# A change to a kernel

A Trainium2 kernel in raw Bass. Each change is traced through the code before it is run; then its result is given, and at the end why.

## The inputs

The reference program's inputs, by name, type and shape:

~~~text
x: float32 [625, 768]
src: int32 [10625]
dst: int32 [10625]
edge_type_3: int32 [10625]
edge_type_34: int32 [10625]
node_type_3: int32 [625]
L0_gnn_W_rel: float32 [34, 768, 768]
L0_gnn_W_root: float32 [768, 768]
L0_gnn_b_rgcn: float32 [768]
L0_gnn_W_gcn: float32 [768, 768]
L0_gnn_b_gcn: float32 [768]
L1_gnn_W1: float32 [768, 768]
L1_gnn_b1: float32 [768]
L1_gnn_W2: float32 [768, 768]
L1_gnn_b2: float32 [768]
L2_gnn_node_emb: float32 [3, 128]
L2_gnn_w_rel1: float32 [3, 896, 896]
L2_gnn_w_root1: float32 [896, 896]
L2_gnn_b1: float32 [896]
L2_gnn_w_rel2: float32 [3, 896, 768]
L2_gnn_w_root2: float32 [896, 768]
L2_gnn_b2: float32 [768]
L2_gnn_w_rel3: float32 [3, 768, 768]
L2_gnn_w_root3: float32 [768, 768]
L2_gnn_b3: float32 [768]
L3_gnn_W: float32 [768, 768]
L3_gnn_b: float32 [768]
~~~

## The kernel

This version passes the check below. Parts that the changes do not touch are left out, as marked.

~~~python
from collections import namedtuple
from contextlib import ExitStack
import concourse.bass as bass
from concourse import mybir
ALU = mybir.AluOpType
ACT = mybir.ActivationFunctionType
AX_X = mybir.AxisListType.X
F32 = mybir.dt.float32
F32R = mybir.dt.float32r
F16 = mybir.dt.float16
I32 = mybir.dt.int32
U16 = mybir.dt.uint16
N = 625
NT = 5
NP = N // NT
NPC = NP + 1
NC = NT * NPC
BANK = 512
PART = (NC // 4 * 2 + 2, NC - NC // 4 * 2 - 2)
LEFT = BANK - PART[0]
TILES_LEFT = BANK - 3 * NPC
NODES_LEFT = BANK - 3 * NP
E = 10625
EP = 125
EC = E // EP
SLOT = 128
LOT = 6
UNIT = 3
# ... lines 29 to 40 left out
    def sem(name):
        made.append(nc.alloc_semaphore(f"{tag}_{name}"))
        return made[-1]
# ... lines 44 to 54 left out
def row_scales(v, then, dve, inverted, rooted, count, moments, stats, var, rstd, tmp, tiles):
    at = slice(tiles[0], tiles[-1] + 1)
# ... lines 57 to 112 left out
def layer_buffers(nc, tag, ctx, width, out_width, mean, relations):
    fc = width // 128
    made = {}
    def sb(name, shape, dt):
        made[name] = ctx.enter_context(nc.sbuf_tensor(f"{tag}_{name}", shape, dt))
# ... lines 118 to 133 left out
    made["ps_g"] = ctx.enter_context(nc.psum_tensor(f"{tag}_ps_g", [128, 2, 2 * BANK], F32))
# ... lines 135 to 138 left out
def layer(nc, block, sem, buffers, index, before, tag, h, parts, a, width, out_width, bias, w_rel, relations,
# ... lines 140 to 217 left out
    def _(act):
# ... lines 219 to 252 left out
        if norm:
            for i, group in enumerate(GROUPS):
                at = slice(group[0], group[-1] + 1)
# ... lines 256 to 265 left out
    def _(dve):
        v = nc.vector
        chain = [0]
        def then(ins):
            chain[0] += 1
            ins.then_inc(step, 1)
            dve.wait_ge(step, chain[0])
# ... lines 273 to 280 left out
        def take(s, first, last, relation=None):
            for d in range(NT):
                dve.wait_ge(o_summed, s * NT + d + 1)
                ps = ps_o[0:NP, d % 2, :, 0:half]
                to = (x if into_x else h)[:, d, 0:out_width].rearrange("p (a o) -> p a o", a=2)
# ... lines 286 to 316 left out
        def normalise_group(i, group):
            at = slice(group[0], group[-1] + 1)
# ... lines 319 to 376 left out
    def _(pe):
        t = nc.tensor
        def products(s):
            for d in range(NT):
# ... lines 381 to 384 left out
                for a_half in range(2):
                    cols = slice(a_half * half, (a_half + 1) * half)
                    for f in range(fc):
# ... lines 388 to 394 left out
                        mm = t.matmul(out, g_lo[:, f, rows], w_hi[:, f, cols], start=False, stop=(f == fc - 1))
# ... lines 396 to 398 left out
        def over_edges(s):
            for f in range(fc):
# ... lines 401 to 407 left out
                for k in range(NT):
                    if not mean and f == 0 and index > 0:
                        wait_rows(k)
                    for part, rows in enumerate((h_hi, h_lo)):
                        for p in range(2):
                            at, cols = (LEFT, slice(0, PART[0])) if p == 0 else (BANK, slice(PART[0], NC))
                            mm = t.matmul(ps_g[:, buf, at:at + PART[p]], rows[:, k, f * 128:(f + 1) * 128],
# ... lines 415 to 417 left out
        if root:
            for f in range(fc):
                if f >= 2:
                    pe.wait_ge(g_ready, f - 1)
                for d in range(NT):
                    if f == 0:
                        wait_rows(d)
                    at = TILES_LEFT + column(d)
                    mm = t.transpose(ps_g[:, f % 2, at:at + NP], h[:, d, f * 128:(f + 1) * 128], ident[0:NP, 0:NP])
                mm.then_inc(g_summed, 1)
            products(0)
        if mean:
            with pe.Fori(0, relations) as r:
                pe.wait_ge(a_ready, r + 2)
                if count_rows:
                    pe.wait_ge(g_ready, step_of(r) * fc)
                    for d in range(NT):
                        for k in range(NT):
                            mm = t.matmul(ps_g[0:NP, 1, 2 * d:2 * d + 2], a[:, k, column(d):column(d) + NP], ones[:],
# ... lines 437 to 445 left out
def prepare(nc, tag, types, units, src, dst, etype, x_dram, w_root, bias, w_first, x, h, ident, slot_dst, src_index,
# ... lines 447 to 450 left out
    tiles = UNIT * units
# ... lines 452 to 463 left out
    with ExitStack() as ctx:
        def sb(name, shape, dt):
            return ctx.enter_context(nc.sbuf_tensor(f"{tag}_{name}", shape, dt))
        sem = semaphores(nc, tag, ctx)
        raw = sb("raw", [EP, 3, EC], I32)
        key = sb("key", [EP, EC], F16)
        loads = sb("loads", [EP, 2, EC], F16)
        iota = sb("iota", [SLOT, tiles], F16)
# ... lines 472 to 494 left out
        node_iota = early[:, 6 * types * EC - NP * group:6 * types * EC].rearrange("p (s t) -> p s t", t=group)
# ... lines 496 to 499 left out
        ends = sb("ends", [types, 1], F32)
# ... lines 501 to 506 left out
        tile_of = sb("tile_of", [EP, EC], F16)
        slot_of = sb("slot_of", [EP, EC], F16)
        slot_iota = sb("slot_iota", [EP, SLOT, chunk], F16)
        tile_iota = sb("tile_iota", [EP, tiles, chunk], F16)
        is_slot = sb("is_slot", [EP, SLOT, chunk], F16)
        slot_flat = sb("at_slot", [SLOT, 2 * 2 * SLOT * chunk], F16)
        tile_flat = sb("is_tile", [SLOT, 2 * tiles * chunk], F16)
        at_slot = slot_flat[0:EP].rearrange("p (b i s c) -> p b i s c", b=2, i=2, c=chunk)
        is_tile = tile_flat[0:EP].rearrange("p (b t c) -> p b t c", b=2, c=chunk)
# ... lines 516 to 521 left out
        count = sb("count", [NP, NT, units], F16)
# ... lines 523 to 553 left out
        bank = ctx.enter_context(nc.psum_tensor(f"{tag}_ps", [SLOT, 8, BANK], F32))
# ... lines 555 to 578 left out
        consts_ready = sem("consts_ready")
# ... lines 580 to 582 left out
        iotas_ready = sem("iotas_ready")
# ... lines 584 to 635 left out
        def _(sp):
# ... lines 637 to 647 left out
            for at in halves():
                sp.dma_start(rows.rearrange("(k p) f -> p k f", p=NP)[at], h[at, :, 0:width]).then_inc(rows_stored, 16)
# ... lines 650 to 665 left out
        def _(pool):
            g = nc.gpsimd
            def count_up(to, pattern, base=0, channel=0):
                g.iota(to, pattern, base=base, channel_multiplier=channel,
                       allow_small_or_imprecise_dtypes=True).then_inc(consts_ready, 1)
            def keep(to, op, pattern, fill):
                g.affine_select(out=to, in_=to, compare_op=op, fill=fill, base=0, pattern=pattern, channel_multiplier=-1)\
                    .then_inc(consts_ready, 1)
            count_up(iota[:], [[1, tiles]])
            g.memset(ones[:], 1.0).then_inc(consts_ready, 1)
            g.memset(lower[:], 1.0).then_inc(consts_ready, 1)
            g.memset(earlier[:], 1.0).then_inc(consts_ready, 1)
            g.memset(diagonal[:], 0.0).then_inc(consts_ready, 1)
            g.memset(upto[:], 1.0).then_inc(consts_ready, 1)
            pool.wait_ge(consts_ready, 6)
# ... lines 681 to 684 left out
            g.memset(ident[:], 0.0).then_inc(consts_ready, 1)
            g.memset(ones_f[:], 1.0).then_inc(consts_ready, 1)
            g.memset(empty_rows[:], 0.0).then_inc(consts_ready, 1)
            g.memset(zeros[:], 0.0).then_inc(consts_ready, 1)
# ... lines 689 to 691 left out
            pool.wait_ge(consts_ready, 17)
# ... lines 693 to 701 left out
        def _(act):
# ... lines 703 to 705 left out
            act.wait_ge(consts_ready, 1)
            s.copy(key_iota, iota[0:EP, 0:types].unsqueeze(2).broadcast_to([EP, types, EC])).then_inc(key_iota_ready, 1)
            act.wait_ge(consts_ready, 10)
            s.copy(earlier_keys, earlier[:].unsqueeze(2).broadcast_to([EC, EC, types])).then_inc(earlier_ready, 1)
            s.copy(diagonal_keys, diagonal[:].unsqueeze(2).broadcast_to([types, types, EC])).then_inc(diagonal_ready, 1)
            s.copy(slot_iota[:], iota[0:EP, 0:SLOT].unsqueeze(2).broadcast_to([EP, SLOT, chunk])).then_inc(iotas_ready, 1)
            s.copy(tile_iota[:], iota[0:EP, :].unsqueeze(2).broadcast_to([EP, tiles, chunk])).then_inc(iotas_ready, 1)
            act.wait_ge(inverted, 1)
            s.activation(rstd[:], rstd[:], ACT.Sqrt).then_inc(rooted, 1)
            act.wait_ge(consts_ready, 18)
            s.copy(ident16[:], ident[:]).then_inc(iotas_ready, 1)
# ... lines 717 to 720 left out
            for f in range(fc):
                act.wait_ge(turned, f + 1)
                s.copy(root_g[:, f, 0:4 * NP], bank[:, 2 * (f % 2), 0:4 * NP])
                s.copy(root_g[:, f, 4 * NP:N], bank[:, 2 * (f % 2) + 1, 0:NP]).then_inc(root_g_ready, 1)
            s.copy(node_iota, iota[:, 1:NP + 1].unsqueeze(2).broadcast_to([SLOT, NP, group])).then_inc(node_iota_ready, 1)
            act.wait_ge(rows_stored, 32)
            def take(n):
                act.wait_ge(o_summed, n + 1)
                s.copy(h[:, n // 2, n % 2 * half:(n % 2 + 1) * half], bank[0:NP, 4 + n % 2, 0:half]).then_inc(o_taken, 1)
            take(0)
            mid = SLOT // 2
            s.copy(rank_iotas[:, 0:mid, :],
                   rank_iota[0:NP, 0:mid].unsqueeze(2).broadcast_to([NP, mid, part_units])).then_inc(rank_iota_ready, 1)
            take(1)
            s.copy(rank_iotas[:, mid:SLOT, :],
                   rank_iota[0:NP, mid:SLOT].unsqueeze(2).broadcast_to([NP, mid, part_units])).then_inc(rank_iota_ready, 1)
# ... lines 737 to 739 left out
            s.copy(node_number[:], node_col[:].unsqueeze(2).broadcast_to([NP, NT, units])).then_inc(rank_iota_ready, 1)
# ... lines 741 to 745 left out
            s.copy(count_rows[:, 4 * NP:N], bank[0:units, 1, 0:NP]).then_inc(count_rows_ready, 1)
# ... lines 747 to 753 left out
        def _(dve):
            v = nc.vector
            chain = [0]
            def then(ins):
                chain[0] += 1
                ins.then_inc(step, 1)
                dve.wait_ge(step, chain[0])
# ... lines 761 to 788 left out
            v.tensor_scalar(behind[:], iota[0:types, 0:units], ends[:, 0:1], None, ALU.is_ge).then_inc(behind_ready, 1)
# ... lines 790 to 807 left out
            def slots_of_chunk(n):
                at = slice(n * chunk, (n + 1) * chunk)
                if n == 0:
                    dve.wait_ge(iotas_ready, 2)
# ... lines 812 to 827 left out
            v.tensor_scalar(same_type[:], type_row[:], type_col[:], None, ALU.is_equal).then_inc(same_ready, 1)
# ... lines 829 to 846 left out
            for n in range(tiles // group):
                if n >= 2:
                    dve.wait_ge(nodes_used, n - 1)
                v.tensor_tensor(is_node[:, n % 2], node_iota,
                                node_of[:, n * group:(n + 1) * group].unsqueeze(1).broadcast_to([SLOT, NP, group]),
                                ALU.is_equal).then_inc(nodes_ready, 1)
# ... lines 853 to 855 left out
            v.tensor_copy(count[:], by_tile).then_inc(count_ready, 1)
# ... lines 857 to 864 left out
            def is_rank_of(i):
                k, at = i // 2, slice(i % 2 * part_units, (i % 2 + 1) * part_units)
# ... lines 867 to 898 left out
            for b in range(2):
                at, ps = rows_of(b, 0)
                ins = v.tensor_copy(row_list[:, at, :], ps)
            ins.then_inc(list_ready, 1)
            for b in range(2):
                at, ps = rows_of(b, 1)
                ins = v.tensor_copy(row_cnt[:, at, :], ps)
            then(ins)
            for b in range(2):
                at, ps = rows_of(b, 2)
# ... lines 909 to 922 left out
        def _(pe):
# ... lines 924 to 928 left out
            def turn(f):
# ... lines 930 to 933 left out
                for d in range(NT):
                    mm = t.transpose(ps_turned(f, d), h[:, d, f * 128:(f + 1) * 128], ident[0:NP, 0:NP])
                mm.then_inc(turned, 1)
            def root(n):
# ... lines 938 to 945 left out
                for f in range(fc):
                    mm = t.matmul(out, root_g[:, f, n // 2 * NP:(n // 2 + 1) * NP], root_w[:, f, cols],
                                  start=False, stop=(f == fc - 1))
                mm.then_inc(o_summed, 1)
            def slots(n):
                pe.wait_ge(chunk_ready, n + 1)
                for c in range(chunk):
                    for i in range(2):
                        mm = t.matmul(ps_slot[:, i, 0:tiles], at_slot[:, n % 2, i, :, c], is_tile[:, n % 2, :, c],
                                      start=(n == 0 and c == 0 and i == 0),
                                      stop=(n == EC // chunk - 1 and c == chunk - 1), skip_group_check=True)
                mm.then_inc(chunk_used, 1)
            def counts(n):
                pe.wait_ge(nodes_ready, n + 1)
                for i in range(group):
                    tile = n * group + i
                    u, j = tile // UNIT, tile % UNIT
                    mm = t.matmul(ps_count[:, NT * u:NT * (u + 1)], is_node[:, n % 2, :, i], in_tile[:, :, tile],
                                  start=(j == 0), stop=(j == UNIT - 1), skip_group_check=True)
                mm.then_inc(nodes_used, 1)
            def invert(i):
                pe.wait_ge(ranks_ready, i + 1)
                k = i // 2
                for n in range(part_units):
                    u = i % 2 * part_units + n
                    mm = t.matmul(ps_row(u), is_rank[:, i % 2, :, n], load[:, k, :, :, u],
                                  start=(k == 0 and u % per_row == 0), stop=(k == NT - 1 and u in (per_row - 1, units - 1)),
                                  skip_group_check=True)
                mm.then_inc(ranks_used, 1)
            pe.wait_ge(consts_ready, 10)
            pe.wait_ge(keys_ready, 1)
            for k in range(types):
                mm = t.matmul(ps_tile[:, k, :], is_key[:, k, :], ones[0:EP, 0:2], start=True, stop=True, skip_group_check=True)
            mm.then_inc(tiles_summed, 1)
# ... lines 980 to 1025 left out
            for k in range(NT):
                mm = t.matmul(ps_distinct, ones[0:NP, 0:1], present[:, k, :], start=(k == 0), stop=(k == NT - 1),
                              skip_group_check=True)
            mm.then_inc(nodes_ranked, 1)
            pe.wait_ge(count_ready, 1)
            pe.wait_ge(iotas_ready, 3)
            pe.wait_ge(root_g_ready, fc)
            for k in range(NT):
                mm = t.matmul(ps_count_rows(k), count[:, k, :], ident16[0:NP, 0:NP], start=True, stop=True,
                              skip_group_check=True)
            mm.then_inc(counts_turned, 1)
            root(5)
            pe.wait_ge(count_rows_ready, 1)
            for k in range(NT):
                mm = t.matmul(ps_whole[:, k, :], count_rows[:, k * NP:(k + 1) * NP], same_type[:], start=True, stop=True,
                              skip_group_check=True)
            mm.then_inc(whole_summed, 1)
# ... lines 1043 to 1051 left out
            t.transpose(ps_list[0:tiles - SLOT, 1, :], flat[:, SLOT:tiles], ident[:]).then_inc(list_turned, 1)
            root(8)
            root(9)
# ... lines 1055 to 1061 stand in the diff
    fc = width // 128
    half = width // 2
    keys = second.kinds * NT * 2
    tiles2 = LOTS * keys
    room = LOTS * SLOT
# ... lines 1067 to 1073 stand in the diff
        sem = semaphores(nc, tag, ctx)
        src_now = sb("src_now", [SLOT, UNIT], I32)
        row_now = sb("row_now", [SLOT, UNIT], I32)
# ... lines 1077 to 1085 left out
        bank = ctx.enter_context(nc.psum_tensor(f"{tag}_ps", [SLOT, 8, BANK], F32))
        ps_flat = bank[:].rearrange("p b c -> p (b c)")
        ps_y = [ps_flat[:, j * width:(j + 1) * width] for j in range(UNIT)]
        ps_g = bank[:, 5:7, :]
# ... lines 1090 to 1096 stand in the diff
        zero = sb("zero", [EP, 1], F32)
# ... lines 1098 to 1105 stand in the diff
        again = sb("again", [1, 1], F32)
        slot_src2 = sb("slot_src2", [SLOT, tiles2], F16)
        slot_dst2 = sb("slot_dst2", [SLOT, tiles2], F32)
        cnt_flat = sb("cnt", [NP, keys * HALF], U16)
        cnt = cnt_flat[:].rearrange("p (k c) -> p k c", c=HALF)
# ... lines 1111 to 1118 stand in the diff
        val = sb("val", [EP, 3, EC], F32)
        node_tile = sb("node_tile", [EP, 2, EC], F32)
# ... lines 1121 to 1123 left out
        before = sb("before", [EP, keys], F32)
# ... lines 1125 to 1130 left out
        emb_count, emb_dim = second.emb.shape
# ... lines 1132 to 1152 left out
        consts_ready = sem("consts_ready")
        counted = sem("counted")
# ... lines 1155 to 1160 stand in the diff
        key_counted = sem("key_counted")
        key_copied = sem("key_copied")
        adj_stored = sem("adj_stored")
        step = sem("step")
        pass_step = sem("pass_step")
# ... lines 1166 to 1172 stand in the diff
            return nc.s_assert_within(k, 0, keys - 1, skip_runtime_bounds_check_because="two keys for each of key_units units")
        def pass_number(p):
            return nc.s_assert_within(p, 1, passes_max - 1, skip_runtime_bounds_check_because="passes_max bounds their number")
        def column_group(n):
            return nc.s_assert_within(n, 0, list_units - 1, skip_runtime_bounds_check_because="list_units bounds their number")
        def count_passes(eng):
            return eng.value_load(passes[0:1, 0:1], min_val=2, max_val=passes_max)
        def columns_again(eng):
            return eng.value_load(passes[0:1, 1:2], min_val=1, max_val=list_units)
        def keys_again(eng):
            return eng.value_load(passes[0:1, 2:3], min_val=1, max_val=keys)
        def kinds_again(eng):
            return eng.value_load(passes[0:1, 3:4], min_val=1, max_val=second.kinds)
        def tiles_again(eng):
            return eng.value_load(passes[0:1, 4:5], min_val=1, max_val=2 * NT)
        def tile_number(a):
            return nc.s_assert_within(a, 0, 2 * NT - 1, skip_runtime_bounds_check_because="two halves for each of NT tiles")
        def has_third(eng, u):
            return eng.value_load(plan[0:1, 1, bass.ds(u, 1)], min_val=0, max_val=1)
        def if_third(eng, third, body):
# ... lines 1193 to 1198 left out
        def sums_in_bank(i, tiles):
            per = per_bank(tiles)
            to = bank[:, 3 + i - 2, :] if is_spare(i) else ps_g[:, i % 2, :]
# ... lines 1202 to 1207 left out
        def _(sp):
            def load(u, first):
# ... lines 1210 to 1212 left out
                sp.dma_start(list_now[:], targets[bass.ds(u, 1), :].broadcast_to([SLOT, UNIT_COLS])).then_inc(list_loaded, 16)
# ... lines 1214 to 1225 left out
            sp.dma_start(emb_rows[:], second.emb.unsqueeze(0).broadcast_to([NP, emb_count, emb_dim])).then_inc(types_loaded, 16)
# ... lines 1227 to 1230 left out
            with sp.Fori(1, count_passes(sp)) as n:
                p = pass_number(n)
                again_keys = keys_again(sp)
                with sp.Fori(0, kinds_again(sp)) as kind:
                    with sp.Fori(0, tiles_again(sp)) as m:
                        k = key_number(2 * NT * kind + m)
                        sp.wait_ge(key_copied, keys * p + k + 2)
                        sp.dma_start(halves[bass.ds(k, 1), :, :].rearrange("a p c -> p (a c)"),
                                     cnt[:, bass.ds(k, 1), :].rearrange("p a c -> p (a c)")).then_inc(adj_stored, 16)
# ... lines 1240 to 1242 left out
        def _(pool):
# ... lines 1244 to 1246 left out
            def gather(u, n):
                nc.gpsimd.tensor_copy(src_now[:], src_index[:, bass.ds(UNIT * u, UNIT)]).then_inc(index_ready, 1)
# ... lines 1249 to 1253 left out
            def scatter(u, n, third):
                nc.gpsimd.tensor_copy(row_now[:], row_index[:, bass.ds(UNIT * u, UNIT)]).then_inc(index_ready, 1)
# ... lines 1256 to 1270 left out
            def thirds_to(u):
                return pool.value_load(plan[0:1, 2, bass.ds(u, 1)], min_val=0, max_val=units)
            def iota(to, pattern):
                nc.gpsimd.iota(to, pattern, base=0, channel_multiplier=0,
                               allow_small_or_imprecise_dtypes=True).then_inc(consts_ready, 1)
            nc.gpsimd.nop().then_inc(y_free, 1)
            nc.gpsimd.nop().then_inc(index_ready, 1)
            iota(key_iota[:], [[1, keys]])
            nc.gpsimd.memset(zero[:], 0.0).then_inc(consts_ready, 1)
            nc.gpsimd.memset(ones[:], 1.0).then_inc(consts_ready, 1)
            nc.gpsimd.memset(lower[:], 1.0).then_inc(consts_ready, 1)
            pool.wait_ge(consts_ready, 4)
# ... lines 1283 to 1292 stand in the diff
            gather(2, 3)
            scatter(0, 4, has_third(pool, 0))
            rest = pool.value_load(plan[0:1, 3, 1:2], min_val=0, max_val=units - 4)
            with pool.Fori(0, rest) as n:
# ... lines 1297 to 1300 left out
                nc.gpsimd.nop().then_inc(y_free, 1)
                scatter(u + 1, 2 * u + 6, has_third(pool, u + 1))
            rest = pool.value_load(plan[0:1, 3, 1:2], min_val=0, max_val=units - 4)
            last = nc.s_assert_within(rest, 0, units - 4, skip_runtime_bounds_check_because="units - 1 bounds their number")
            for i in range(2):
                added(last + i, has_third(pool, last + i), thirds_to(last + i))
                nc.gpsimd.nop().then_inc(y_free, 1)
# ... lines 1308 to 1310 left out
        def _(act):
            nc.scalar.preload_act_table(ACT.Copy)
            def split_e(u, j):
                if not (isinstance(u, int) and u == 0):
                    act.wait_ge(gathered[j], 16 * u)
                nc.scalar.copy(e_hi[:, j, :], e_raw[:, j, :]).then_inc(e_hi_ready, 1)
            def split_w(u, f):
                act.wait_ge(w_loaded[f], 16 * u + 16)
                nc.scalar.copy(w_hi[:, f, :], w_raw[:, f, :]).then_inc(w_hi_ready, 1)
            def copy_key(k):
                act.wait_ge(key_counted, k + 3)
                nc.scalar.copy(cnt[:, bass.ds(k, 1), :].rearrange("p a c -> p (a c)"), ps_b[0:NP, 0:HALF])\
                    .then_inc(key_copied, 1)
            def one_unit(u, key_pair=None, more=True):
                third = has_third(act, u)
                def split_g(tiles):
                    per = per_bank(tiles)
                    for f in range(0, fc, per):
                        act.wait_ge(g_summed, fc * u + f + per)
                        nc.scalar.copy(g_hi[:, f:f + per, 0:tiles * SLOT], sums_in_bank(f // per, tiles)).then_inc(g_hi_ready, per)
                        if f == 0:
                            split_w(u, fc - 1)
                if_third(act, third, split_g)
                if more:
                    for j in range(UNIT):
                        split_e(u + 1, j)
                for f in range(fc - 1 if more else 0):
                    act.wait_ge(w_used, fc * u + f + 1)
                    split_w(u + 1, f)
                    if f >= fc - 3 and key_pair is not None:
                        copy_key(key_number(2 * key_pair + f - (fc - 3)))
                def take_y(tiles):
                    act.wait_ge(w_used, fc * u + fc)
                    act.wait_ge(y_free, u + 1)
                    for j in range(tiles):
                        ins = nc.scalar.activation(y[:, j, :], ps_y[j], ACT.Copy,
                                                   scale=row_inv[:, bass.ds(UNIT * u + j, 1)])
                    ins.then_inc(y_ready, 2)
                if_third(act, third, take_y)
            for j in range(UNIT):
                split_e(0, j)
            for f in range(fc - 1):
# ... lines 1353 to 1365 stand in the diff
        def _(dve):
            v = nc.vector
            chain = [0]
            def then(ins):
# ... lines 1370 to 1376 stand in the diff
                for j in range(2, NT):
                    then(v.scalar_tensor_tensor(node_tile[:], val[:, 0:2, :], float(j * NP), node_tile[:],
                                                ALU.is_ge, ALU.add))
                then(v.scalar_tensor_tensor(loads[:, 0, :], node_tile[:, 0, :], float(-NP), val[:, 0, :], ALU.mult, ALU.add))
# ... lines 1381 to 1397 stand in the diff
                then(v.tensor_scalar(passes[:, 0:1], passes[:, 0:1], 2, None, ALU.max))
                then(v.tensor_scalar(again[:], most[:], float(room), None, ALU.is_gt))
                then(v.tensor_scalar(passes[:, 1:2], again[:], float(list_units - 1), 1.0, ALU.mult, ALU.add))
                for i, most_keys in ((2, keys), (3, second.kinds), (4, 2 * NT)):
                    then(v.tensor_scalar(passes[:, i:i + 1], again[:], float(most_keys - 1), 1.0, ALU.mult, ALU.add))
                then(v.tensor_scalar(before[:], ps_b[0:EP, 256:256 + keys], 1.0, None, ALU.subtract))
                then(v.tensor_tensor(before[:, 1:keys], before[:, 1:keys], ends[:, 0:keys - 1], ALU.subtract))
                for k in range(keys):
# ... lines 1406 to 1411 stand in the diff
                    then(v.tensor_tensor(place[:, 0:low * EC], place[:, 0:low * EC], place[:, (left - low) * EC:left * EC],
                                         ALU.add))
# ... lines 1414 to 1420 stand in the diff
                then(v.tensor_scalar(lo_i[:], pos_i[:], SLOT - 1, None, ALU.bitwise_and))
                then(v.tensor_copy(hi[:], hi_i[:]))
# ... lines 1423 to 1429 stand in the diff
                for t in range(emb_count):
                    ins = v.tensor_scalar(is_type[:, t, :], type_f[:], float(t), None, ALU.is_equal)
                then(ins)
                for t in range(emb_count):
                    for k in range(NT):
                        to = second.h[:, k, width:width + emb_dim]
                        if t == 0:
                            ins = v.tensor_scalar(to, emb_rows[:, t, :], is_type[:, t, k:k + 1], None, ALU.mult)
# ... lines 1438 to 1454 stand in the diff
                v.tensor_scalar(slot_dst2[:], ps_b[:, tiles2:2 * tiles2], 1.0, None, ALU.subtract).then_inc(lists_taken, 1)
                dve.wait_ge(lists_taken, 2 * p + 2)
                dve.sem_inc(waited, 1)
            def key_onehots(k, b, before=0):
                dve.wait_ge(key_counted, k + before + 1)
                at = slot_src2[:, bass.ds(LOTS * k, LOTS)]
                v.tensor_tensor(is_src[:, b], node_iotas[:], at.unsqueeze(1).broadcast_to([SLOT, NP, LOTS]), ALU.is_equal)
                for j in range(LOTS):
                    ins = v.tensor_scalar(is_dst[:, b, j, :], node_iota[:], slot_dst2[:, bass.ds(LOTS * k + j, 1)], None,
                                          ALU.is_equal)
                ins.then_inc(onehots_ready, 1)
            def make_pick(u):
                dve.wait_ge(list_loaded, 16 * u + 16)
                for j in range(UNIT):
                    ins = v.tensor_scalar(pick[:, j, :], list_now[:], slot_dst[:, bass.ds(UNIT * u + j, 1)], None,
                                          ALU.is_equal)
                ins.then_inc(picked, 1)
            def split_e(u, j):
                dve.wait_ge(e_hi_ready, UNIT * u + j + 1)
                v.tensor_tensor(e_lo[:, j, :], e_raw[:, j, :], e_hi[:, j, :].bitcast(F32), ALU.subtract)\
# ... lines 1475 to 1479 left out
            def one_unit(u, beside=None, more=True):
                third = has_third(dve, u)
                def split_g(tiles):
                    per = per_bank(tiles)
                    for f in range(0, fc, per):
                        dve.wait_ge(g_hi_ready, fc * u + f + per)
                        at = slice(0, tiles * SLOT)
                        v.tensor_tensor(g_lo[:, f:f + per, at], sums_in_bank(f // per, tiles),
                                        g_hi[:, f:f + per, at].bitcast(F32), ALU.subtract).then_inc(g_ready, per)
                        if f == 0:
                            split_w(u, fc - 1)
                if_third(dve, third, split_g)
                if not more:
                    return
                make_pick(u + 1)
                for j in range(UNIT):
                    split_e(u + 1, j)
                if beside is not None:
                    beside()
# ... lines 1499 to 1520 stand in the diff
            flat = adj_all[:].rearrange("p k c -> p (k c)")
            by_type = cnt.rearrange("p (t a) c -> p t (a c)", t=second.kinds)
# ... lines 1523 to 1530 left out
            with dve.Fori(1, count_passes(dve)) as n:
# ... lines 1532 to 1536 left out
                    dve.wait_ge(pass_step, PASS_STEPS * p - PASS_STEPS + done[0])
                then_again(v.tensor_scalar(rank[:], rank[:], float(room), None, ALU.subtract))
                tiles_of_edges(then_again)
# ... lines 1540 to 1546 stand in the diff
                again_keys = keys_again(dve)
                with dve.Fori(0, kinds_again(dve)) as kind:
                    with dve.Fori(0, tiles_again(dve)) as n:
                        k = key_number(2 * NT * kind + n)
                        key_onehots(k, 0, keys * p)
                        dve.wait_ge(key_counted, keys * p + k + 3)
                        for whole, i in ((half_rows, tile_number(n)), (cnt, k)):
                            at = whole[:, bass.ds(i, 1), :].rearrange("p a c -> p (a c)")
                            ins = v.tensor_tensor(at, at, ps_b[0:NP, 0:HALF], ALU.add)
                        ins.then_inc(key_copied, 1)
                dve.wait_ge(key_copied, keys * p + again_keys + 1)
                dve.sem_inc(waited, 1)
# ... lines 1559 to 1568 stand in the diff
                pe.wait_ge(key_copied, k + before + 1)
                pe.wait_ge(onehots_ready, k + before + 1)
                for j in range(LOTS):
                    mm = t.matmul(ps_b[0:NP, 0:HALF], is_src[:, b, :, j], is_dst[:, b, j, :],
                                  start=(j == 0), stop=(j == LOTS - 1), skip_group_check=True)
                mm.then_inc(key_counted, 1)
            def close_lists():
                t.matmul(ps_b[:, 0:2], zeros[:], zeros[:, 0:2], start=False, stop=True, skip_group_check=True)\
                    .then_inc(lists_summed, 1)
            def one_unit(u, key_pair=None):
                third = has_third(pe, u)
                def sums_and_products(tiles):
                    cols = tiles * SLOT
                    pe.wait_ge(picked, u + 1)
                    pe.wait_ge(e_ready, UNIT * u + UNIT)
                    per = per_bank(tiles)
                    for f in range(fc):
                        i = f // per
                        if f % per == 0 and is_spare(i):
                            pe.wait_ge(y_ready, 2 * u + 2)
                        elif f % per == 0:
                            pe.wait_ge(g_ready, fc * u + max(i - 3, 0) * per + 2)
                        sums = sums_in_bank(f // per, tiles)[:, f % per, :]
                        for j in range(UNIT):
                            for part, e in enumerate((e_hi, e_lo)):
                                mm = t.matmul(sums, e[:, j, f * 128:(f + 1) * 128], pick[:, j, 0:cols],
                                              start=(j == 0 and part == 0), stop=(j == UNIT - 1 and part == 1))
                        if f % per == per - 1:
                            mm.then_inc(g_summed, per)
                    pe.wait_ge(y_ready, 2 * u + 2)
                    for f in range(fc):
                        if f >= fc - 2 and key_pair is not None:
                            count_key(key_number(2 * key_pair + f - (fc - 2)), f - (fc - 2))
                        pe.wait_ge(g_ready, fc * u + (max(f, 3) if tiles > 2 else f) + 3)
                        pe.wait_ge(w_ready, fc * u + f + 1)
                        for j in range(tiles):
                            at = slice(j * SLOT, (j + 1) * SLOT)
                            for g, w in ((g_hi, w_hi), (g_hi, w_lo), (g_lo, w_hi)):
                                for o0, o1 in (((0, 512), (512, width)) if j % 2 == 0 else ((0, 256), (256, width))):
                                    opens = (j * width + o0) % BANK == 0
                                    mm = t.matmul(ps_y[j][:, o0:o1], g[:, f, at], w[:, f, o0:o1],
                                                  start=(f == 0 and opens and g is g_hi and w is w_hi),
# ... lines 1611 to 1637 stand in the diff
                        count_key(key_number(2 * NT * kind + n), 0, keys * p)
def gnn_kernel(nc, d, out):
    dim = d["x"].shape[1]
    wide = dim + d["L2_gnn_node_emb"].shape[1]
    types0 = d["L0_gnn_W_rel"].shape[0]
    types2 = d["L2_gnn_w_rel1"].shape[0]
    units = slots_of(types0, UNIT) // UNIT
# ... lines 1645 to 1648 left out
    with ExitStack() as ctx:
        x = ctx.enter_context(nc.sbuf_tensor("x_rows", [NP, NT, dim], F32))
        h = ctx.enter_context(nc.sbuf_tensor("h_rows", [NP, NT, wide], F32))
        ident = ctx.enter_context(nc.sbuf_tensor("ident", [128, 128], F32))
        adj_all = ctx.enter_context(nc.sbuf_tensor("adj_all", [NP, NT, NC], U16))
        dinv = ctx.enter_context(nc.sbuf_tensor("dinv", [NP, NT], F32))
        with ExitStack() as part:
            def sb(name, shape, dt):
                return part.enter_context(nc.sbuf_tensor(name, shape, dt))
# ... lines 1658 to 1661 left out
            plan = sb("s0_plan", [1, 4, units], I32)
            e_raw = sb("e_raw", [SLOT, UNIT, dim], F32)
# ... lines 1664 to 1670 left out
        parts = [ctx.enter_context(nc.sbuf_tensor(f"h_{part}", [NP, NT, wide], F32R)) for part in ("hi", "lo")]
        a = ctx.enter_context(nc.sbuf_tensor("a", [NP, NT, NC], F32R))
        sem = semaphores(nc, "layers", ctx)
# ... lines 1674 to 1677 left out
        before = (rows_split, None, 0)
        index = 0
        def next_layer(*args, **how):
            nonlocal before, index
            before = layer(nc, block, sem, buffers, index, before, *args, **how)
# ... lines 1683 to 1714 left out
~~~

## The check

Each version is built for the chip and then run in the instruction-level simulator with its race detector on. The run must end, and the outputs must be finite and agree with the reference within bounds. A version can fail by a data race, a semaphore race, a deadlock, NaN or inf, wrong values, a read of memory that it has not written, or a refusal by the build. The simulator fills memory that was never written with NaN and refuses most reads of bytes that still belong to an earlier tile.

## Change 1, to the kernel above

~~~diff
--- before.py
+++ after.py
@@ -1055,7 +1055,8 @@
 HALF = NC // 2
 LOTS = 4
 PASS_STEPS = 9
-COLUMNS = 5
+COLUMNS = 17
+LEAD = 4
 Background = namedtuple("Background", "src dst etype kinds adj adj_all ident h node_types emb")
 def add_means(nc, tag, units, w_rel, rows, sums, plan, src_index, slot_dst, row_index, row_inv, targets, e_raw, w_raw, second):
     width = rows.shape[1]
@@ -1067,7 +1068,8 @@
     passes_max = (E + room - 1) // room
     list_units = EC // COLUMNS
     key_units = keys // 2
-    assert EC % COLUMNS == 0 and list_units + key_units <= w_rel.shape[0] and 2 * tiles2 <= 256
+    lead_units = LEAD + list_units
+    assert EC % COLUMNS == 0 and lead_units + key_units < w_rel.shape[0] and 2 * tiles2 <= 256
     with ExitStack() as ctx:
         def sb(name, shape, dt):
             return ctx.enter_context(nc.sbuf_tensor(f"{tag}_{name}", shape, dt))
@@ -1090,7 +1092,7 @@
         ps_b = bank[:, 7, :]
         key_iota = sb("key_iota", [EP, keys], F32)
         slot_iota = sb("slot_iota", [EP, SLOT, COLUMNS], F16)
-        tile_iota = sb("tile_iota", [EP, tiles2], F16)
+        tile_iota = sb("tile_iota", [EP, tiles2, COLUMNS], F16)
         node_iota = sb("node_iota", [SLOT, HALF], F16)
         node_iotas = sb("node_iotas", [SLOT, NP, LOTS], F16)
         zeros = sb("zeros", [SLOT, SLOT], F16)
@@ -1098,8 +1100,10 @@
         ones = sb("ones", [EP, EP], F16)
         lower = sb("lower", [EP, EP], F16)
         hi = sb("hi", [EP, EC], F32)
+        tile_of = sb("tile_of", [EP, EC], F16)
         slot_of = sb("slot_of", [EP, EC], F16)
         loads = sb("loads", [EP, 2, EC], F32)
+        values = sb("values", [EP, 2, EC], F16)
         rank = sb("rank", [EP, EC], F32)
         over = sb("over", [EP, EC], F32)
         passes = sb("passes", [1, 5], I32)
@@ -1111,8 +1115,13 @@
         place = cnt_flat[:, 0:2 * keys * EC].bitcast(F32)
         is_key = cnt_flat[:, 2 * keys * EC:3 * keys * EC].bitcast(F16).rearrange("p (k c) -> p k c", c=EC)
         running = place.rearrange("p (k c) -> p k c", c=EC)
-        is_slot = sb("is_slot", [EP, SLOT, COLUMNS], F16)
-        is_tile = sb("is_tile", [EP, COLUMNS, 2, tiles2], F16)
+        def column_rows(slots, tiles):
+            return (slots[0:EP, 0:SLOT * COLUMNS].rearrange("p (s c) -> p s c", c=COLUMNS),
+                    tiles[0:EP, 0:2 * tiles2 * COLUMNS].rearrange("p (a t c) -> p a t c", a=2, c=COLUMNS))
+        first_rows = cnt_flat[:].bitcast(F16)
+        first_rows = column_rows(first_rows[:, 2 * tiles2 * COLUMNS:], first_rows)
+        again_slot = sb("again_slot", [EP, SLOT * COLUMNS], F16)
+        again_rows = column_rows(again_slot[:], e_raw[:].rearrange("p j f -> p (j f)").bitcast(F16))
         is_src = sb("is_src", [SLOT, 2, NP, LOTS], F16)
         is_dst = sb("is_dst", [SLOT, 2, LOTS, HALF], F16)
         raw = sb("raw", [EP, 3, EC], I32)
@@ -1155,6 +1164,8 @@
         summed = sem("summed")
         columns_ready = sem("columns_ready")
         columns_used = sem("columns_used")
+        base_ready = sem("base_ready")
+        iotas_ready = sem("iotas_ready")
         lists_summed = sem("lists_summed")
         lists_taken = sem("lists_taken")
         onehots_ready = sem("onehots_ready")
@@ -1166,7 +1177,7 @@
         def count(eng):
             return eng.value_load(plan[0:1, 3, 0:1], min_val=1, max_val=units - 1)
         def last_unit(eng):
-            return eng.value_load(plan[0:1, 3, 2:3], min_val=list_units + key_units + 1, max_val=units - 2)
+            return eng.value_load(plan[0:1, 3, 2:3], min_val=lead_units + key_units + 1, max_val=units - 2)
         def unit(u):
             return nc.s_assert_within(u, 0, units - 2, skip_runtime_bounds_check_because="units - 1 bounds their number")
         def key_number(k):
@@ -1283,10 +1294,7 @@
             nc.gpsimd.affine_select(out=lower[:], in_=lower[:], compare_op=ALU.is_gt, fill=0.0, base=0,
                                     pattern=[[1, EP]], channel_multiplier=-1).then_inc(consts_ready, 1)
             nc.gpsimd.memset(zeros[:], 0.0).then_inc(consts_ready, 1)
-            iota(slot_iota[:], [[1, SLOT], [0, COLUMNS]])
-            iota(tile_iota[:], [[1, tiles2]])
             iota(node_iota[:], [[1, HALF]])
-            iota(node_iotas[:], [[1, NP], [0, LOTS]])
             pool.wait_ge(e_ready, UNIT)
             gather(1, 2)
             pool.wait_ge(e_ready, 2 * UNIT)
@@ -1353,13 +1361,20 @@
                 split_w(0, f)
             nc.scalar.nop().then_inc(y_ready, 2)
             nc.scalar.nop().then_inc(key_copied, 1)
-            with act.Fori(0, list_units) as n:
+            with act.Fori(0, LEAD) as n:
+                one_unit(unit(n))
+            act.wait_ge(consts_ready, 7)
+            for to, count_to, times in ((slot_iota, SLOT, COLUMNS), (tile_iota, tiles2, COLUMNS), (node_iotas, NP, LOTS)):
+                at = to.shape[0]
+                nc.scalar.copy(to[:], node_iota[0:at, 0:count_to].unsqueeze(2).broadcast_to([at, count_to, times]))\
+                    .then_inc(iotas_ready, 1)
+            with act.Fori(LEAD, lead_units) as n:
                 one_unit(unit(n))
             with act.Fori(0, key_units) as n:
-                one_unit(unit(n + list_units), n)
+                one_unit(unit(n + lead_units), n)
             act.wait_ge(key_copied, keys + 1)
             nc.scalar.dma_start(second.adj.rearrange("k a p c -> p (k a) c"), cnt).then_inc(adj_stored, 16)
-            with act.Fori(list_units + key_units, last_unit(act)) as n:
+            with act.Fori(lead_units + key_units, last_unit(act)) as n:
                 one_unit(unit(n))
             one_unit(unit(last_unit(act)), more=False)
         @block.vector
@@ -1370,7 +1385,8 @@
                 chain[0] += 1
                 ins.then_inc(step, 1)
                 dve.wait_ge(step, chain[0])
-            def positions():
+            ends = running[:, :, EC - 1]
+            def keys_of_edges():
                 dve.wait_ge(edges_loaded, 48)
                 then(v.tensor_copy(val[:], raw[:]))
                 then(v.tensor_scalar(node_tile[:], val[:, 0:2, :], float(NP), None, ALU.is_ge))
@@ -1381,17 +1397,18 @@
                 then(v.tensor_tensor(loads[:, 1, :], node_tile[:, 1, :], val[:, 1, :], ALU.add))
                 then(v.tensor_scalar(upper[:], loads[:, 1, :], float(HALF), None, ALU.is_ge))
                 then(v.scalar_tensor_tensor(loads[:, 1, :], upper[:], float(-HALF), loads[:, 1, :], ALU.mult, ALU.add))
-                then(v.tensor_scalar(loads[:], loads[:], 1.0, None, ALU.add))
+                then(v.tensor_scalar(values[:], loads[:], 1.0, None, ALU.add))
                 then(v.scalar_tensor_tensor(key[:], val[:, 2, :], float(NT), node_tile[:, 0, :], ALU.mult, ALU.add))
                 then(v.scalar_tensor_tensor(key[:], key[:], 2.0, upper[:], ALU.mult, ALU.add))
                 dve.wait_ge(consts_ready, 5)
                 then(v.tensor_tensor(is_key, key_iota[:].unsqueeze(2).broadcast_to([EP, keys, EC]),
                                      key[:].unsqueeze(1).broadcast_to([EP, keys, EC]), ALU.is_equal))
+            def running_counts():
                 then(v.tensor_tensor_scan(place, is_key.rearrange("p k c -> p (k c)"),
                                           zero[:].broadcast_to([EP, keys * EC]), 0.0, ALU.add, ALU.add))
-                ends = running[:, :, EC - 1]
                 then(v.tensor_copy(part_cnt[:, 0:1], ends[:, 0:1]))
                 v.tensor_tensor(part_cnt[:, 1:keys], ends[:, 1:keys], ends[:, 0:keys - 1], ALU.subtract).then_inc(counted, 1)
+            def places_by_key():
                 dve.wait_ge(summed, 1)
                 then(v.tensor_reduce(most[:], ps_b[0:1, 256 + keys:256 + 2 * keys], AX_X, ALU.max))
                 then(v.tensor_scalar(passes[:, 0:1], most[:], 1.0 / room, (room - 1) / (2 * room), ALU.mult, ALU.add))
@@ -1406,6 +1423,7 @@
                     ins = v.scalar_tensor_tensor(running[:, k, :], running[:, k, :], before[:, k:k + 1], is_key[:, k, :],
                                                  ALU.add, ALU.mult)
                 then(ins)
+            def places():
                 left = keys
                 while left > 1:
                     low = left // 2
@@ -1414,7 +1432,7 @@
                     left -= low
                 then(v.tensor_copy(rank[:], place[:, 0:EC]))
                 tiles_of_edges(then)
-                dve.wait_ge(consts_ready, 10)
+                embeddings()
             def tiles_of_edges(then):
                 then(v.tensor_copy(pos_i[:], rank[:]))
                 then(v.tensor_scalar(hi_i[:], pos_i[:], 7, None, ALU.logical_shift_right))
@@ -1423,7 +1441,7 @@
                 then(v.tensor_copy(slot_of[:], lo_i[:]))
                 then(v.tensor_scalar(over[:], hi[:], float(LOTS), float(tiles2), ALU.is_ge, ALU.mult))
                 then(v.scalar_tensor_tensor(over[:], key[:], float(LOTS), over[:], ALU.mult, ALU.add))
-                then(v.tensor_tensor(hi[:], hi[:], over[:], ALU.add))
+                then(v.tensor_tensor(tile_of[:], hi[:], over[:], ALU.add))
             def embeddings():
                 dve.wait_ge(types_loaded, 32)
                 then(v.tensor_copy(type_f[:], type_i[:]))
@@ -1438,17 +1456,22 @@
                         else:
                             ins = v.scalar_tensor_tensor(to, emb_rows[:, t, :], is_type[:, t, k:k + 1], to, ALU.mult, ALU.add)
                     then(ins)
-            def columns(n, before=0):
+            def columns(n, before=0, where=first_rows):
+                is_slot, is_tile = where
                 dve.wait_ge(columns_used, n + before + 1)
                 at = bass.ds(COLUMNS * n, COLUMNS)
-                v.tensor_tensor(is_slot[:], slot_iota[:], slot_of[:, at].unsqueeze(1).broadcast_to([EP, SLOT, COLUMNS]),
+                v.tensor_tensor(is_tile[:, 0], tile_iota[:], tile_of[:, at].unsqueeze(1).broadcast_to([EP, tiles2, COLUMNS]),
+                                ALU.is_equal).then_inc(base_ready, 1)
+                v.tensor_tensor(is_slot, slot_iota[:], slot_of[:, at].unsqueeze(1).broadcast_to([EP, SLOT, COLUMNS]),
                                 ALU.is_equal)
-                for c in range(COLUMNS):
-                    col = bass.ds(COLUMNS * n + c, 1)
-                    for i in range(2):
-                        ins = v.tensor_scalar(is_tile[:, c, i, :], tile_iota[:], hi[:, col], loads[:, i, col],
-                                              ALU.is_equal, ALU.mult)
-                ins.then_inc(columns_ready, 1)
+                dve.wait_ge(base_ready, 2 * n + 2 * before + 1)
+                v.tensor_tensor(is_tile[:, 1], is_tile[:, 0],
+                                values[:, 1, at].unsqueeze(1).broadcast_to([EP, tiles2, COLUMNS]), ALU.mult)\
+                    .then_inc(base_ready, 1)
+                dve.wait_ge(base_ready, 2 * n + 2 * before + 2)
+                v.tensor_tensor(is_tile[:, 0], is_tile[:, 0],
+                                values[:, 0, at].unsqueeze(1).broadcast_to([EP, tiles2, COLUMNS]), ALU.mult)\
+                    .then_inc(columns_ready, 1)
             def take_lists(p):
                 dve.wait_ge(lists_summed, p + 1)
                 v.tensor_scalar(slot_src2[:], ps_b[:, 0:tiles2], 1.0, None, ALU.subtract).then_inc(lists_taken, 1)
@@ -1499,22 +1522,23 @@
                 for f in range(fc - 1):
                     split_w(u + 1, f)
             v.engine_nop().then_inc(g_ready, 2)
-            positions()
-            embeddings()
             make_pick(0)
             for j in range(UNIT):
                 split_e(0, j)
             for f in range(fc - 1):
                 split_w(0, f)
+            for n, beside in enumerate((keys_of_edges, running_counts, places_by_key, places)):
+                one_unit(n, beside)
+            dve.wait_ge(iotas_ready, 3)
             with dve.Fori(0, list_units) as n:
-                one_unit(unit(n), lambda: columns(n))
+                one_unit(unit(n + LEAD), lambda: columns(n))
             take_lists(0)
             with dve.Fori(0, key_units) as n:
                 def pair():
                     for b in range(2):
                         key_onehots(key_number(2 * n + b), b)
-                one_unit(unit(n + list_units), pair)
-            with dve.Fori(list_units + key_units, last_unit(dve)) as n:
+                one_unit(unit(n + lead_units), pair)
+            with dve.Fori(lead_units + key_units, last_unit(dve)) as n:
                 one_unit(unit(n))
             one_unit(unit(last_unit(dve)), more=False)
             adj_all = second.adj_all
@@ -1540,7 +1564,7 @@
                 assert done[0] == PASS_STEPS
                 dve.sem_inc(waited, 1)
                 with dve.Fori(0, columns_again(dve)) as n:
-                    columns(column_group(n), list_units * p)
+                    columns(column_group(n), list_units * p, again_rows)
                 take_lists(p)
                 dve.wait_ge(adj_stored, 16 * keys * p - 16 * keys + 16)
                 dve.sem_inc(waited, 1)
@@ -1559,10 +1583,11 @@
         @block.tensor
         def _(pe):
             t = nc.tensor
-            def columns(n, before=0):
+            def columns(n, before=0, where=first_rows):
+                is_slot, is_tile = where
                 pe.wait_ge(columns_ready, n + before + 1)
                 for c in range(COLUMNS):
-                    mm = t.matmul(ps_b[:, 0:2 * tiles2], is_slot[:, :, c], is_tile[:, c, :, :].rearrange("p a t -> p (a t)"),
+                    mm = t.matmul(ps_b[:, 0:2 * tiles2], is_slot[:, :, c], is_tile[:, :, :, c],
                                   start=False, stop=False, skip_group_check=True)
                 mm.then_inc(columns_used, 1)
             def count_key(k, b, before=0):
@@ -1611,27 +1636,31 @@
                                                   stop=(f == fc - 1 and g is g_lo), skip_group_check=True)
                         mm.then_inc(w_used, 1)
                 if_third(pe, third, sums_and_products)
+            t.nop().then_inc(columns_used, 1)
+            t.nop().then_inc(key_counted, 2)
+            with pe.Fori(0, 2) as n:
+                one_unit(unit(n))
             pe.wait_ge(consts_ready, 6)
             pe.wait_ge(counted, 1)
             t.matmul(ps_b[0:EP, 256:256 + keys], lower[:], part_cnt[:], start=True, stop=True, skip_group_check=True)
             t.matmul(ps_b[0:EP, 256 + keys:256 + 2 * keys], ones[:], part_cnt[:], start=False, stop=True,
                      skip_group_check=True).then_inc(summed, 1)
-            t.nop().then_inc(columns_used, 1)
-            t.nop().then_inc(key_counted, 2)
+            with pe.Fori(2, LEAD) as n:
+                one_unit(unit(n))
             with pe.Fori(0, list_units) as n:
-                one_unit(unit(n))
+                one_unit(unit(n + LEAD))
                 columns(n)
             close_lists()
             with pe.Fori(0, key_units) as n:
-                one_unit(unit(n + list_units), n)
-            with pe.Fori(list_units + key_units, count(pe)) as n:
+                one_unit(unit(n + lead_units), n)
+            with pe.Fori(lead_units + key_units, count(pe)) as n:
                 one_unit(unit(n))
             with pe.Fori(1, count_passes(pe)) as n:
                 p = pass_number(n)
                 pe.wait_ge(key_copied, keys * p + 1)
                 t.matmul(ps_b[:, 0:2], zeros[:], zeros[:, 0:2], start=True, stop=False, skip_group_check=True)
                 with pe.Fori(0, columns_again(pe)) as n:
-                    columns(column_group(n), list_units * p)
+                    columns(column_group(n), list_units * p, again_rows)
                 close_lists()
                 with pe.Fori(0, kinds_again(pe)) as kind:
                     with pe.Fori(0, tiles_again(pe)) as n:
~~~

### Trace

1. Hunks in order.
- Constants: COLUMNS 5 to 17, LEAD = 4.
- `lead_units` and a new assert.
- `tile_iota` grows to [EP, tiles2, 17].
- `tile_of` F16 and `values` F16 are added.
- `is_slot`/`is_tile` become views: `first_rows` over `cnt_flat`, `again_rows` over `again_slot` and `e_raw`.
- Semaphores `base_ready` and `iotas_ready` are added.
- `last_unit` min_val changes.
- Pool loses three iotas.
- ACT gets a LEAD loop and three broadcast copies.
- DVE: `positions` is split in four, the result of `tiles_of_edges` moves to `tile_of`, `columns` is rewritten, and the four parts run beside units 0 to 3.
- PE: two units run before the `lower`/`ones` matmuls, two after, with shifted indices and strided `is_tile` operands.

2. Sizes. EC = 125-row split of 10625 = 85, and 85 % 17 = 0, so list_units = 5. The split (0,256),(256,width) on PE caps width at 768, and the three `ps_y` slices fit that. keys = 10 * kinds, and `2 * tiles2 <= 256` gives keys <= 32. With keys = 30, tiles2 = 120, is_tile takes 2*120*17 = 4080 F16 and is_slot 128*17 = 2176, together 6256 of 30*315 = 9450. With keys = 20 the sum is 2720 + 2176 = 4896 of 6300. `e_raw` gives 3*768*2 = 4608 F16 against 4080. The views fit for two or three kinds; kinds itself is in no printed line.

3. Space. At keys = 30, in bytes: slot_iota +3072, tile_iota +3840, tile_of +170, values +340, again_slot +4352, old is_slot -1280, old is_tile -2400. That nets about 8 KB. The total is not formable from the printed lines, so this stays a small open risk.

4. Constants. Do the waits still meet their counts? Pool increments: key_iota 1, zero 2, ones 3, lower 4, the select 5, zeros 6, node_iota 7. ACT waits 7, DVE 5, PE 6; the old wait for 10 is removed. The ACT copies read `node_iota[0:at, 0:count_to]` with counts 128, tiles2 and 125, all below 315, and integers there are exact in F16. DVE waits `iotas_ready` 3 before `columns`, and ACT had waited for node_iota, so the DVE read of node_iota is ordered too.

5. Deadlock in the lead. PE runs units 0 and 1, then waits `counted` 1. Unit 1 on PE needs `w_ready` for unit 1, which DVE issues after `keys_of_edges` beside unit 0; that needs edges_loaded and consts 5, neither behind PE unit 1 in the printed lines. DVE unit 1 does make_pick(2), split_e(2), then `running_counts`, which increments `counted`. PE then issues the sums and `summed`, and unit 2. DVE's unit 2 first takes g from PE's unit 2, then waits `summed` 1, already issued ahead. Unit 3 runs `places`. ACT does units 0 to 3, then the copies, which block nobody before DVE's wait. The chain advances.

6. PSUM bank 7. The `lower` matmul has start=True and covers 125 partitions, so all four quadrants' bits in the bank clear; the `ones` matmul at 256+keys is start=False and overwrites. DVE reads them beside unit 2. PE's first `columns` write comes after unit 4 and `columns_ready` 1, which DVE issues after those reads. Columns 0:2*tiles2 have clear bits, so the first write overwrites. No collision follows.

7. Aliasing in pass 0. Could `first_rows` overwrite live `place` or `is_key`? The last reader is `then(v.tensor_copy(rank[:], place[:, 0:EC]))`, waited on `step`, before unit 4. At the other end ACT's copy_key writes `cnt` only after key_counted 3, a PE matmul behind every column matmul in order. Ordered at both ends.

8. `columns` by hand. n=0: waits columns_used 1 (the nop), base_ready 1 after the equality, 2 after the first product, columns_ready 1 on the third. n=2: waits columns_used 3, base_ready 5, 6. n=4: columns_used 5, base_ready 9, 10. Pass 1, n=0, before=5: columns_used 6, base_ready 11, 12. The counts match. The write of is_tile[:,0] over itself waits for its reader. The PE operand `is_tile[:, :, :, c]` is [EP, 2, tiles2] with step 17, a legal pattern, and its column order (a, t) is the same as before.

9. `again_rows` writes `e_raw` in pass 1. The last gathers are ordered through ACT's `gathered` wait and DVE's `e_hi_ready` wait for the last unit, and DVE's own reads are covered by its later `step` wait, the `then(ins)` after the `adj_all` sums. Pool's scatter sends y. No unordered access appears, though the gather body is left out.

10. Number ranges in F16. `values` is at most 315 and exact. In pass 0, `tile_of` = hi + 4*key + (tiles2 when hi >= 4), at most a few hundred. What of pass 1? It always runs: `count_passes` has min 2 and `passes` is raised with `2, None, ALU.max`. It opens with `v.tensor_scalar(rank[:], rank[:], float(room), None, ALU.subtract)`, room = 4*128 = 512. An edge with rank 0 becomes -512. `pos_i` is int32 -512; `logical_shift_right` by 7 works on the raw 32-bit pattern (the Trainium skill's page on DVE scalar operands and raw-bit mode says logical shifts are exact on the 32-bit lane), giving 0xFFFFFE00 >> 7 = 33554428. `hi` is F32 and holds it.

11. Is that value meant to be harmless? Before, `hi[:] + over[:]` stayed in F32 and matched no tile_iota entry. An arithmetic reading, -4, would instead hit a neighbouring key's tile, so the passing code needs the large one. Now `then(v.tensor_tensor(tile_of[:], hi[:], over[:], ALU.add))` writes about 3.3e7 into F16, whose largest finite value is 65504. The result is inf. Every edge of rank below 512 does this, on any schedule; rank 0 of any nonempty key suffices. The following `is_equal` would give 0 and the lists would stay right, so outputs would be finite, but an inf has been made on the way. The Trainium skill does not say that VectorE saturates this conversion.

12. PASS_STEPS: one subtract plus eight in `tiles_of_edges` is 9, unchanged, so the assert holds.

13. Weighing. Aliasing, semaphore counts and order of the lead units close. The certain defect is the F16 overflow in `tile_of` in pass 1, reached on every run. Whether it stops the run depends on the finite check covering intermediates, and the check's wording for infinities suggests it does. Build space is a weaker second risk. The forecast is an inf in `tile_of` on the way.

Verdict before the run: it produces NaN or inf (chance of passing: 27 in 100).

### Result

The version produced NaN or inf.

~~~text
NonfiniteError: l0_means_tile_of has 255000 nonfinite elements, 100%
~~~

## Trying a fix

Steps 10 and 11 found it. The 255000 elements are 125 × 120 × 17: `tile_of`, broadcast for the comparison in `columns`, all nonfinite because every rank there is below 512. The F16 `tile_of` sets it off. A repair must bound `hi` before the F16 store.

~~~diff
--- before.py
+++ after.py
@@ -1442,5 +1442,5 @@
                 then(v.tensor_scalar(over[:], hi[:], float(LOTS), float(tiles2), ALU.is_ge, ALU.mult))
                 then(v.scalar_tensor_tensor(over[:], key[:], float(LOTS), over[:], ALU.mult, ALU.add))
-                then(v.tensor_tensor(tile_of[:], hi[:], over[:], ALU.add))
+                then(v.scalar_tensor_tensor(tile_of[:], hi[:], float(tiles2), over[:], ALU.min, ALU.add))
             def embeddings():
                 dve.wait_ge(types_loaded, 32)
~~~

A `hi` below 4 is untouched. Any larger one is capped at 120, and `over` already adds 120, so the sum matches no tile and is at most 356, exact in F16. One instruction replaces one, so PASS_STEPS stays 9 and no buffer grows. The remaining risk is a later fault in pass 1, chiefly `again_rows` over `e_raw`, whose gather body is left out; its waits look sufficient, so a pass is likely. Chance of passing: 86 in 100.

The patched version passed the check.

The run confirms that bounding `hi` lets the version pass the check; it was not run on a chip. The patch only quiets the check: with it or without it these entries match no tile in pass 1, so the lists are the same. It gives up nothing. "Any larger one is capped at 120" is false: 4 to 83 stay unchanged, though 356 still holds as a bound. "A repair must bound `hi` before the F16 store" is too strong: an F32 `tile_of` would also hold the value. No other printed place needs mending.

## Why change 1 failed

The rule is that a finite F32 value beyond the F16 range does not stay finite in the check's F16 store, even where it is meant only to match nothing. The objection to nonfinite values is the message's; the logical shift on raw bits is a rule of the Trainium skill's page on DVE scalar operands. Before the change the sum stayed in F32 `hi`, which protected these lines. On the chip, inf or a clamped 65504 would match no tile.

On a chip. Only the checker objects to this; by the code and the pages no harm to the result on a chip follows (not run).

The trace in hindsight. Step 11 decided it, on the arithmetic of step 10, and both hold. The result settles the space doubt of step 3, since the version was built and ran. It settles the number of kinds left open in step 2: 120 tiles mean keys = 30 and kinds = 3. Step 2 also sized `e_raw` with the cap of 768, and that is its width: `e_raw` is [SLOT, UNIT, dim], and `dim` is 768 by the shape of x. It also settles step 13's doubt whether intermediates are checked. Step 9 leaned on a gather body that is left out, and step 5 on left-out loads; the patched version has the same lines there and passed.

To carry over. When a result moves from F32 to F16, trace the out-of-range values the old code relied on to match nothing, such as a logical shift of a negative int32 in a later pass, and not only the values in normal use.
